# Reworked opening schedule of the attention phase: token normalisation split over two engines, first value block transposed on the tensor engine, second unit's projection reordered

A Trainium2 kernel in raw Bass for eight cores, reviewed for correctness before it was run.

## The reference

~~~python
import numpy as np
import jax
import jax.numpy as jnp
def _softmax(x, axis=-1):
    return jax.nn.softmax(x, axis=axis)
def _gelu(x):
    return jax.nn.gelu(x, approximate=True)
def _silu(x):
    return jax.nn.silu(x)
def _sigmoid(x):
    return jax.nn.sigmoid(x)
def _layernorm(x, axis=-1, eps=1e-5):
    m = jnp.mean(x, axis=axis, keepdims=True)
    v = jnp.var(x, axis=axis, keepdims=True)
    return (x - m) / jnp.sqrt(v + eps)
def _scatter_add(tgt, idx, src, axis=0):
    return tgt.at[idx].add(src)
def _segment_sum(src, seg, n):
    return jax.ops.segment_sum(src, seg, n)
kernel_name = 'mk_sandwich_d1_jaxref_2048_8c7254'
def setup_inputs(seed: int = 0):
    np.random.seed(seed)
    _w = jnp.asarray
    def _L0_attn_setup():
        import jax, jax.numpy as jnp
        import numpy as np
        HIDDEN = 2048
        HEADS = 16
        HEAD_DIM = HIDDEN // HEADS
        NEG = -10000000000.0
        key = jax.random.key(seed)
        k1, k2, k3 = jax.random.split(key, 3)
        x = jax.random.normal(k1, (2, 2048, HIDDEN), dtype=jnp.float32)
        w_qkv = jax.random.normal(k2, (HIDDEN, 3 * HIDDEN), dtype=jnp.float32) / np.sqrt(HIDDEN)
        w_out = jax.random.normal(k3, (HIDDEN, HIDDEN), dtype=jnp.float32) / np.sqrt(HIDDEN)
        return {'x': x, 'w_qkv': w_qkv, 'w_out': w_out}
    _L0_attn_in = _L0_attn_setup()
    def _L0_ffn_setup():
        import jax, jax.numpy as jnp
        import numpy as np
        NUM_EXPERTS = 8
        RANK = 16
        TOP_K = 2
        SCALING = 32.0 / RANK
        IN_F = 2048
        OUT_F = 2048
        key = jax.random.key(seed)
        k1, k2, k3, k4, k5 = jax.random.split(key, 5)
        B, T = (4, 2048)
        x = jax.random.normal(k1, (B, T, IN_F), dtype=jnp.float32)
        bound_w = 1.0 / np.sqrt(IN_F)
        weight = jax.random.uniform(k2, (OUT_F, IN_F), jnp.float32, -bound_w, bound_w)
        lora_A = jax.random.uniform(k3, (NUM_EXPERTS, RANK, IN_F), jnp.float32, -bound_w, bound_w)
        lora_B = 0.02 * jax.random.normal(k4, (NUM_EXPERTS, OUT_F, RANK), dtype=jnp.float32)
        router_w = jax.random.uniform(k5, (NUM_EXPERTS, IN_F), jnp.float32, -bound_w, bound_w)
        return {'x': x, 'weight': weight, 'lora_A': lora_A, 'lora_B': lora_B, 'router_w': router_w}
    _L0_ffn_in = _L0_ffn_setup()
    _d = {
        "L0_attn_x": _L0_attn_in["x"],
        "L0_attn_w_qkv": _L0_attn_in["w_qkv"],
        "L0_attn_w_out": _L0_attn_in["w_out"],
        "L0_ffn_weight": _L0_ffn_in["weight"],
        "L0_ffn_lora_A": _L0_ffn_in["lora_A"],
        "L0_ffn_lora_B": _L0_ffn_in["lora_B"],
        "L0_ffn_router_w": _L0_ffn_in["router_w"],
    }
    _x0 = _d["L0_attn_x"]
    _d["L0_attn_x"] = jax.random.normal(jax.random.fold_in(jax.random.key(seed), 1), (8, 2048, 2048), dtype=_x0.dtype)
    del _x0
    return _d
def reference(L0_attn_x, L0_attn_w_qkv, L0_attn_w_out, L0_ffn_weight, L0_ffn_lora_A, L0_ffn_lora_B, L0_ffn_router_w):
    def _L0_attn_ref(x, w_qkv, w_out):
        import jax, jax.numpy as jnp
        import numpy as np
        HIDDEN = 2048
        HEADS = 16
        HEAD_DIM = HIDDEN // HEADS
        NEG = -10000000000.0
        b, s, _ = x.shape
        qkv = x @ w_qkv
        qkv = qkv.reshape(b, s, 3, HEADS, HEAD_DIM)
        q, k, v = (qkv[:, :, 0], qkv[:, :, 1], qkv[:, :, 2])
        scale = jnp.sqrt(jnp.float32(HEAD_DIM)).astype(x.dtype)
        q = q / scale
        scores = jnp.einsum('bqhd,bkhd->bhqk', q, k)
        causal_mask = jnp.arange(s)[:, None] >= jnp.arange(s)[None, :]
        scores = jnp.where(causal_mask[None, None], scores, NEG)
        attn = jax.nn.softmax(scores, axis=-1)
        out = jnp.einsum('bhqk,bkhd->bqhd', attn, v).reshape(b, s, HIDDEN)
        return out @ w_out
    def _L0_ffn_ref(x, weight, lora_A, lora_B, router_w):
        import jax, jax.numpy as jnp
        import numpy as np
        NUM_EXPERTS = 8
        RANK = 16
        TOP_K = 2
        SCALING = 32.0 / RANK
        IN_F = 2048
        OUT_F = 2048
        B, T, D = x.shape
        N = B * T
        base = jnp.einsum('btd,od->bto', x, weight)
        logits = jnp.einsum('btd,ed->bte', x, router_w)
        probs = jax.nn.softmax(logits, axis=-1)
        topk_vals, topk_idx = jax.lax.top_k(probs, TOP_K)
        topk_vals = topk_vals / topk_vals.sum(axis=-1, keepdims=True)
        w_dense = jnp.zeros((N, NUM_EXPERTS), dtype=x.dtype).at[jnp.arange(N)[:, None], topk_idx.reshape(N, TOP_K)].set(topk_vals.reshape(N, TOP_K))
        x_flat = x.reshape(N, D)
        Ax = jnp.einsum('nd,erd->ner', x_flat, lora_A)
        expert_out = jnp.einsum('ner,ne,eor->no', Ax, w_dense, lora_B) * SCALING
        return base + expert_out.reshape(B, T, OUT_F)
    x = L0_attn_x
    x = x + _layernorm(_L0_attn_ref(_layernorm(x, axis=-1), L0_attn_w_qkv, L0_attn_w_out), axis=-1)
    x = x + _layernorm(_L0_ffn_ref(_layernorm(x, axis=-1), L0_ffn_weight, L0_ffn_lora_A, L0_ffn_lora_B, L0_ffn_router_w), axis=-1)
    return x
~~~

## The kernel before

This version passed the check below.

Parts that the change does not touch are left out, as marked.

~~~python
import numpy as np
import ml_dtypes
import concourse.bass as bass
import concourse.mybir as mybir
from concourse.bass_utils import run_bass_kernel_spmd
from contextlib import ExitStack
F32 = mybir.dt.float32
BF16 = mybir.dt.bfloat16
AF = mybir.ActivationFunctionType
ALU = mybir.AluOpType
AX = mybir.AxisListType
S = 2048
D = 2048
H = 16
DH = 128
NT = 16
NCH = 16
EXP_BIAS = -20.0
EPS = 1e-5
QSCALE = float(1.0 / np.sqrt(128.0))
UNITS = []
for _b in range(4):
# ... lines 23 to 27 left out
NU = len(UNITS)
AT = {u: i for i, u in enumerate(UNITS)}
# ... lines 30 to 32 left out
RING = 20
# ... lines 34 to 38 left out
def score_bank(x):
    return (4, 5)[x % 2] if x >= SC0[NU - 1] or x < 8 else (4, 5, 2)[x % 3]
def score_bank_before(x):
    for y in range(x - 1, max(x - 6, -1), -1):
        if score_bank(y) == score_bank(x):
            return y + 1
    return 0
def av_bank(a):
    if a in (5, 7):
        return 7
    return 6 if a >= 4 * (NU - 1) - 1 or a % 2 == 0 else 3
STEPS_UNIT = 12
STEPS_LAST = 12
LN_STEPS = {(1, 10): (4, 0), (1, 11): (4, 1), (2, 0): (5, 0), (2, 1): (5, 1),
            (2, 3): (6, 0), (2, 4): (6, 1), (2, 6): (7, 0), (2, 7): (7, 1)}
X_FIRST = {(1, 4): 4, (1, 7): 5, (1, 10): 6, (2, 1): 7, (2, 5): 8, (2, 8): 9,
           (3, 0): 10, (3, 2): 11, (4, 0): 12, (4, 2): 13, (5, 0): 14, (5, 3): 15}
X_NORM = {(1, 7): 4, (1, 10): 5, (2, 1): 6, (2, 4): 7, (2, 8): 8, (2, 11): 9,
          (3, 2): 10, (3, 5): 11, (4, 2): 12, (4, 5): 13, (5, 2): 14, (5, 5): 15}
X_SECOND = {(1, 5): 4, (1, 8): 5, (1, 11): 6, (2, 2): 7, (2, 6): 8, (2, 9): 9,
            (3, 1): 10, (3, 3): 11, (4, 1): 12, (4, 3): 13, (5, 1): 14, (5, 4): 15}
def done_at(i, k):
    if i in (0, 2):
        return k - 9 if k >= 9 else None
    if i == 4:
        return {5: 0, 7: 1, 11: 2}.get(k)
    return k // 4 if k % 4 == 3 else None
def qkv_bank(g):
    return (0, 1, 3)[g % 3] if g < 3 or 6 <= g < 9 else g % 2
def steps(i):
    return STEPS_LAST if i == NU else STEPS_UNIT
def scores_at(i, k):
    if i < 1:
        return []
    n = SC0[i] - SC0[i - 1]
    return [j for j in range(n) if j * 10 // n == k]
def av_at(i, k):
    out = []
    if i >= 2 and k == 0:
        out.append((i - 2, 3))
    if 1 <= i and 9 <= k <= 11:
        out.append((i - 1, k - 9))
    return out
PE_TILES = 8
VW = 144
def build_program():
    nc = bass.Bass("TRN2", target_bir_lowering=False,
                   dynamic_dma_scratch_size=16384)
    x_in = nc.dram_tensor("x", [S, D], F32, kind="ExternalInput").ap()
    wqkv = nc.dram_tensor("wqkv", [H, D, 384], F32, kind="ExternalInput").ap()
    w_out = nc.dram_tensor("w_out", [D, D], F32, kind="ExternalInput").ap()
    weightT = nc.dram_tensor("weightT", [D, D], F32, kind="ExternalInput").ap()
    ra_in = nc.dram_tensor("ra", [D, 136], F32, kind="ExternalInput").ap()
    bflat_in = nc.dram_tensor("bflat", [128, D], F32, kind="ExternalInput").ap()
    out = nc.dram_tensor("out", [S, D], F32, kind="ExternalOutput").ap()
# ... lines 94 to 101 left out
    with ExitStack() as st:
        en = st.enter_context
        def sem(name):
            return nc.alloc_semaphore(name)
        R1 = en(nc.sbuf_tensor("R1", [128, 32768], BF16))
        R2 = en(nc.sbuf_tensor("R2", [128, 32768], BF16))
        R3 = en(nc.sbuf_tensor("R3", [128, 38912], BF16))
        cbuf = en(nc.sbuf_tensor("cbuf", [128, 544], mybir.dt.uint8))
        sst = en(nc.sbuf_tensor("sst", [128, 8 * 32], F32))
        srcp = en(nc.sbuf_tensor("srcp", [128, 4], F32))
        PS = en(nc.psum_tensor("PS", [128, 4096], F32))
# ... lines 113 to 115 left out
        EBIAS = scon[:, 0:1]
        EPSC = scon[:, 1:2]
# ... lines 118 to 139 left out
        snm = small[:, 32:34]
        x2s = R1[:, 16384:20480].bitcast(F32)
        ost = [R1[:, 20480:24576].bitcast(F32), R1[:, 24576:28672].bitcast(F32)]
        def bank(n, w=512):
            return PS[:, 512 * n:512 * n + w]
        def tbank(n):
            return PS[:, 512 * n:512 * n + 512].bitcast(BF16)
        def xt_bank(g):
            return (7, 6, 5, 4, 2, 7, 6, 5)[g] if g < 8 else (7, 2)[g % 2]
        def slot(x):
            return expT[:, 512 * (x % RING):512 * (x % RING) + 512]
        ld_const = sem("ld_const")
        ld_x = [[sem("ld_xa%d" % s) for s in range(4)],
                [sem("ld_xb%d" % s) for s in range(4)]]
        ld_w = [[sem("ld_wa0"), sem("ld_wa1")], [sem("ld_wb0"), sem("ld_wb1")]]
        ld_w1 = sem("ld_w1")
        ld_wo = [sem("ld_wo%d" % q) for q in range(4)]
        ld_xr = [sem("ld_xr%d" % s) for s in range(3)]
        ld_wt = sem("ld_wt")
        ld_ra = sem("ld_ra")
        ld_b = sem("ld_b")
        st_out = [sem("st_out0"), sem("st_out1")]
        x_stats = sem("x_stats")
        x_aggr = sem("x_aggr")
        x_log = sem("x_log")
        x_rstd = sem("x_rstd")
        x_shift = sem("x_shift")
        xn_done = [sem("xn_done0"), sem("xn_done1")]
        xt_done = sem("xt_done")
        xt_copied = sem("xt_copied")
        xd_moved = [sem("xd_moved0"), sem("xd_moved1")]
        ones_set = sem("ones_set")
        qkv_done = sem("qkv_done")
        qkv_copied = sem("qkv_copied")
        v_moved = [sem("v_moved0"), sem("v_moved1")]
        sc_done = sem("sc_done")
        exp_done = sem("exp_done")
        mask_done = sem("mask_done")
        av_done = sem("av_done")
        rcp_done = sem("rcp_done")
        att_done = sem("att_done")
        at_moved = [sem("at_moved0"), sem("at_moved1")]
        op_done = sem("op_done")
        wo_dead = sem("wo_dead")
# ... lines 184 to 217 left out
        def mv(s):
            return sst[:, 32 * s + 24:32 * s + 26]
        def mean(s):
            return sst[:, 32 * s + 24:32 * s + 25]
        def var(s):
            return sst[:, 32 * s + 25:32 * s + 26]
        def lnv(s):
            return sst[:, 32 * s + 26:32 * s + 27]
        def rstd(s):
            return sst[:, 32 * s + 27:32 * s + 28]
        def shift(s):
            return sst[:, 32 * s + 28:32 * s + 29]
        def pair(q):
            return (2, 4, 6)[q % 3]
        def moved(n):
            return 16 * (n // 2 + 1)
        def sp_program(e):
            def load_x(t):
                if t >= 4:
                    e.wait_ge(xn_done[0], t - 3)
                    e.wait_ge(xn_done[1], t - 3)
                for f in range(2):
                    e.dma_start(out=xstage[t % 4][:, 1024 * f:1024 * f + 1024],
                                in_=x_in[128 * t:128 * t + 128,
                                         1024 * f:1024 * f + 1024],
                                max_dma_last_dim=2048).then_inc(ld_x[f][t % 4], 16)
            def turn_tokens(t):
                b, o = t // 4, 128 * (t % 4)
                e.wait_ge(xn_done[0], t + 1)
                e.wait_ge(xn_done[1], t + 1)
                e.dma_start(
                    out=R1[:, 8192 * b:8192 * b + 8192]
                    .rearrange("p (c f) -> p c f", f=512)[:, :, o:o + 128],
                    in_=xln[:, 2048 * (t % 2):2048 * (t % 2) + 2048],
                    transpose=True).then_inc(xd_moved[t % 2], 16)
            def turn_v(i):
                h, b = UNITS[i]
                e.wait_ge(qkv_copied, 3 * i + 3)
                if i == 0:
                    e.wait_ge(ones_set, 1)
                if h >= 2:
                    e.wait_ge(av_done, 4 * (AT[(h - 2, 3)] + 1))
                v = 16 * VW * (h % 2) + VW * 4 * b
                e.dma_start(
                    out=Vaug[:, v:v + 4 * VW]
                    .rearrange("p (k f) -> p k f", f=VW)[:, :, 0:128],
                    in_=VTs[:, 512 * (i % 2):512 * (i % 2) + 512],
                    transpose=True).then_inc(v_moved[i % 2], 16)
            def turn_att(i):
                h, b = UNITS[i]
                e.wait_ge(att_done, 4 * i + 4)
                if b >= 2:
                    e.wait_ge(xn_done[0], NT)
                    e.wait_ge(xn_done[1], NT)
                e.dma_start(
                    out=R2[:].rearrange("p (t f) -> p t f", f=2048)
# ... lines 274 to 283 left out
            def turn_x2(t):
                e.wait_ge(x2n_done, t + 1)
                if t < 2:
                    e.wait_ge(wo_dead, t + 1)
                else:
                    e.wait_ge(ff_done, 4 * (t - 2) + 4)
                e.dma_start(
                    out=x2T[t % 2].rearrange("p (c f) -> p c f", f=128),
                    in_=xln2[t % 2], transpose=True).then_inc(x2_moved[t % 2], 16)
            def store(t):
                e.wait_ge(o_done, 2 * t + 2)
                e.dma_start(out=out[128 * t:128 * t + 128, :], in_=ost[t % 2]
                            ).then_inc(st_out[t % 2], 16)
            e.dma_start(out=cbuf[:], in_=consts_t.ap()).then_inc(ld_const, 16)
            for t in range(4):
                load_x(t)
            e.wait_ge(ld_w1, 16)
            load_x(4)
            load_x(5)
            turn_v(0)
            for t in range(6, 10):
                load_x(t)
            turn_v(1)
            turn_att(0)
            load_x(10)
            load_x(11)
            turn_tokens(8)
            load_x(12)
            turn_tokens(9)
            load_x(13)
            turn_v(2)
            turn_att(1)
            turn_tokens(10)
            load_x(14)
            turn_tokens(11)
            load_x(15)
            turn_v(3)
            turn_att(2)
            turn_tokens(12)
            turn_tokens(13)
            turn_v(4)
            turn_att(3)
            turn_tokens(14)
            turn_tokens(15)
            for i in range(6, NU + 1):
                turn_v(i - 1)
                if i == NU:
                    e.wait_ge(qkv_done, 3 * (AT[(14, 3)] + 1))
                    for q in range(3):
                        load_xr(q)
# ... lines 334 to 344 left out
            for f in range(4):
                if f < 3:
                    e.wait_ge(last_act, f + 2)
                else:
                    e.wait_ge(last_dve, 1)
                e.dma_start(out=out[128 * (NT - 1):128 * NT, 512 * f:512 * f + 512],
                            in_=ost[1][:, 512 * f:512 * f + 512]
                            ).then_inc(st_out[1], 16)
            e.wait_ge(st_out[0], 16 * 8)
            e.wait_ge(st_out[1], 16 * 11)
        def pool_program(e):
            def load_head(h, hh, sem, a=0, b=1024):
                w = 6144 * (h % 2) + 3072 * hh + 3 * a
                e.dma_start(
                    out=wbf[:, w:w + 3 * (b - a)]
                    .rearrange("p (x f) -> p x f", f=384),
                    in_=wqkv[h, 1024 * hh + a:1024 * hh + b, :]
                    .rearrange("(x p) f -> p x f", p=128)).then_inc(sem, 16)
            def load_out(q):
                for f in range(4):
                    e.dma_start(
                        out=R1[:, 8192 * q:8192 * q + 8192]
                        .rearrange("p (x f) -> p x f", f=2048)
                        [:, :, 512 * f:512 * f + 512],
                        in_=w_out[512 * q:512 * q + 512, 512 * f:512 * f + 512]
                        .rearrange("(x p) f -> p x f", p=128)
                    ).then_inc(ld_wo[q], 16)
            def mask(i, u):
                _, b = UNITS[i]
                x = SC0[i] + 4 * b + u
                e.wait_ge(exp_done, x + 1)
                d = slot(x)[:, 128 * u:128 * u + 128]
                e.tensor_tensor(d, d, stri, ALU.mult).then_inc(mask_done)
            e.wait_ge(ld_x[0][1], 16)
            load_head(0, 0, ld_w[0][0])
            load_head(0, 1, ld_w[1][0])
            load_head(1, 0, ld_w[0][1])
            load_head(1, 1, ld_w1, 0, 512)
            load_head(1, 1, ld_w[1][1], 512, 1024)
            e.wait_ge(ld_const, 16)
            for i in range(NU + 1):
                if i >= 1:
                    for u in range(4):
                        mask(i - 1, u)
                if i == NU:
                    break
                h, b = UNITS[i]
                if b == 3 and h + 2 < H:
                    e.wait_ge(qkv_done, 3 * (i + 1))
                    load_head(h + 2, 0, ld_w[0][h % 2])
                    load_head(h + 2, 1, ld_w[1][h % 2])
                if h == H - 1:
                    e.wait_ge(qkv_done, 3 * (i + 1))
                    load_out(b)
            for hh in range(2):
                if hh == 0:
                    e.wait_ge(av_done, 4 * NU)
                else:
                    e.wait_ge(at_moved[0], moved(NU - 2))
                    e.wait_ge(at_moved[1], moved(NU - 1))
                for f in range(4):
                    e.dma_start(
# ... lines 407 to 414 left out
            e.dma_start(out=sra.rearrange("p (x f) -> p x f", f=136),
                        in_=ra_in.rearrange("(x p) f -> p x f", p=128)
                        ).then_inc(ld_ra, 16)
            e.wait_ge(x2_moved[0], moved(0))
            for f in range(4):
                e.dma_start(out=sbf[:, 512 * f:512 * f + 512],
                            in_=bflat_in[:, 512 * f:512 * f + 512]
                            ).then_inc(ld_b, 16)
        def pe_program(e):
            def token_transposes(g):
                t, f = g // 2, g % 2
                e.wait_ge(xn_done[f], t + 1)
                if g >= 8:
                    e.wait_ge(xt_copied, g - 1)
                elif g >= 5:
                    e.wait_ge(xt_copied, g - 4)
                to = tbank(xt_bank(g))
                for j in range(8):
                    c = 2048 * (t % 2) + 1024 * f + 128 * j
                    ins = e.transpose(to[:, 128 * j:128 * j + 128],
                                      xln[:, c:c + 128], sid)
                ins.then_inc(xt_done)
            def project(i, k):
                h, b = UNITS[i]
                m = k // 4
                g = 3 * i + m
                if k == 0:
                    e.wait_ge(ld_w[0][h % 2], 16 * (h // 2 + 1))
                    if b >= 2:
                        e.wait_ge(xd_moved[0], moved(4 * b + 2 - PE_TILES))
                        e.wait_ge(xd_moved[1], moved(4 * b + 3 - PE_TILES))
                if k == 2:
                    e.wait_ge(ld_w[1][h % 2], 16 * (h // 2 + 1))
                    if h == 1:
                        e.wait_ge(ld_w1, 16)
                if k % 4 == 0:
                    e.wait_ge(qkv_copied, g - 1)
                to = bank(qkv_bank(g))
                for c in range(4 * (k % 4), 4 * (k % 4) + 4):
                    w = 6144 * (h % 2) + 384 * c + 128 * m
                    x = 8192 * b + 512 * c
                    ins = e.matmul(to, wbf[:, w:w + 128], R1[:, x:x + 512],
                                   start=(c == 0), stop=(c == 15))
                if k % 4 == 3:
                    ins.then_inc(qkv_done)
            def part(to, m, c, x, n, o=0):
                return e.matmul(to[:, o:o + n], wbf[:, 384 * c + 128 * m:
                                                    384 * c + 128 * m + 128],
                                R1[:, x + 512 * c + o:x + 512 * c + o + n],
                                start=(c == 0), stop=(c == 15))
            def project_first():
                e.wait_ge(xt_copied, 7)
                e.wait_ge(ld_w[0][0], 16)
                for m in range(3):
                    for c in range(8):
                        part(bank(qkv_bank(m)), m, c, 0, 512)
                e.wait_ge(xt_copied, 8)
                e.wait_ge(ld_w[1][0], 16)
                for m in range(3):
                    for c in range(8, NCH):
                        ins = part(bank(qkv_bank(m)), m, c, 0, 512)
                    ins.then_inc(qkv_done)
            def project_third(k):
                t, m = 4 + k // 3, k % 3
                if k < 2:
                    e.wait_ge(qkv_copied, 5 + m)
                if k == 2:
                    e.wait_ge(att_done, 4)
                if m == 0:
                    e.wait_ge(xt_copied, 2 * t + 1)
                for c in range(NCH):
                    if c == 8 and m == 0:
                        e.wait_ge(xt_copied, 2 * t + 2)
                    ins = part(bank(qkv_bank(6 + m)), m, c, 8192, 128,
                               128 * (t - 4))
                if t == 7:
                    ins.then_inc(qkv_done)
            def project_fifth(k):
                m = 2 if k >= 8 else (k // 2) % 2
                g = 12 + m
                o, n = (0, 512) if k >= 8 else (256 * (k // 4), 256)
                if k in (0, 2, 8):
                    e.wait_ge(qkv_copied, g - 1)
                if k in (0, 4):
                    e.wait_ge(xd_moved[0], moved(k // 2))
                    e.wait_ge(xd_moved[1], moved(k // 2 + 1))
                cs = range(4 * (k - 8), 4 * (k - 8) + 4) if k >= 8 else \
                    range(8 * (k % 2), 8 * (k % 2) + 8)
                for c in cs:
                    ins = part(bank(qkv_bank(g)), m, c, 16384, n, o)
                if k in (5, 7, 11):
                    ins.then_inc(qkv_done)
            def score(i, j):
                h, b = UNITS[i]
                x = SC0[i] + j
                if j == 0:
                    e.wait_ge(qkv_copied, 3 * i + 2)
                before = score_bank_before(x)
                if before:
                    e.wait_ge(exp_done, before)
                o = 128 * max(j - 4 * b, 0)
                kq = 2048 * (h % 2) + 128 * j
                q = 512 * (i % 2)
                e.matmul(bank(score_bank(x))[:, o:512], Kb[:, kq:kq + 128],
                         Qr[:, q + o:q + 512], start=True, stop=True
                         ).then_inc(sc_done)
            def attend(i, u):
                h, b = UNITS[i]
                a = 4 * i + u
                last = 4 * b + u
                e.wait_ge(v_moved[i % 2], moved(i))
                e.wait_ge(exp_done, SC0[i] + last + 1)
                e.wait_ge(mask_done, a + 1)
                if a >= 4 * (NU - 1) - 1:
                    e.wait_ge(att_done, a)
                elif a >= 2:
                    e.wait_ge(att_done, a - 1)
                to = bank(av_bank(a))
                for j in range(last + 1):
                    v = 16 * VW * (h % 2) + VW * j
                    ins = e.matmul(to[:, 0:129],
                                   slot(SC0[i] + j)[:, 128 * u:128 * u + 128],
                                   Vaug[:, v:v + 129],
                                   start=(j == 0), stop=(j == last))
                ins.then_inc(av_done)
            def heads_turned(b):
                n = AT[(15, b)]
                e.wait_ge(at_moved[n % 2], moved(n))
                e.wait_ge(at_moved[(n - 1) % 2], moved(n - 1))
            def out_project(t, c, f):
                return e.matmul(bank(4 * (t % 2) + f),
                                R2[:, 2048 * t + 128 * c:
                                   2048 * t + 128 * c + 128],
                                R1[:, 2048 * c + 512 * f:
                                   2048 * c + 512 * f + 512],
                                start=(c == 0), stop=(c == 15))
            e.wait_ge(ld_const, 16)
            for g in range(6):
                token_transposes(g)
            for j in range(6):
                e.matmul(bank(0), sid, xln[:, 0:512], start=True, stop=True)
            token_transposes(6)
            token_transposes(7)
            project_first()
            for i in range(1, NU + 1):
                for k in range(steps(i)):
                    if i == 2:
                        for j in scores_at(i, k):
                            score(i - 1, j)
                        for n, u in av_at(i, k):
                            attend(n, u)
                        project_third(k)
                        if (i, k) in LN_STEPS:
                            t, f = LN_STEPS[i, k]
                            token_transposes(2 * t + f)
                        continue
                    elif i == 4:
                        project_fifth(k)
                    elif i < NU:
                        project(i, k)
                    else:
                        if k == 0:
                            e.wait_ge(qkv_copied, 3 * NU)
                            e.wait_ge(exp_done, SC0[NU - 1])
                            e.wait_ge(att_done, 4 * (NU - 2) + 2)
                            heads_turned(0)
                        if k % 4 == 0:
                            e.wait_ge(ld_wo[k // 4], 64)
                        for f in range(4):
                            out_project(0, k, f)
                    for j in scores_at(i, k):
                        score(i - 1, j)
                    for n, u in av_at(i, k):
                        attend(n, u)
                    if (i, k) in LN_STEPS:
                        t, f = LN_STEPS[i, k]
                        token_transposes(2 * t + f)
            e.wait_ge(exp_done, SC0[NU])
            for c in range(12):
                out_project(1, c, 0)
            attend(NU - 1, 3)
            for c in range(12):
# ... lines 597 to 626 left out
            def feed(t, f):
                q = 2 * t + f // 2
                if f % 2 == 0:
                    if q >= 3:
                        e.wait_ge(o_done, q - 2)
                    else:
                        e.wait_ge(x2_done, 2 * NT - 2 if q == 0 else 2 * NT)
                to = bank(pair(q) + f % 2)
                for c in range(NCH):
# ... lines 636 to 651 left out
            def turn_u(t):
                e.wait_ge(u_done, t + 1)
                e.transpose(tbank(1)[:, 0:128], su, sid).then_inc(ut_done)
            def feed_experts(t, f):
                q = 2 * t + f // 2
# ... lines 657 to 659 left out
            e.wait_ge(ld_wt, 128)
            e.wait_ge(x2_moved[0], moved(0))
            feed(0, 0)
            feed(0, 1)
# ... lines 664 to 671 left out
            for t in range(1, NT):
                e.wait_ge(x2_moved[t % 2], moved(t))
                route(t)
                feed(t, 0)
# ... lines 676 to 683 left out
        def dve_program(e):
            def x_first(t):
                e.wait_ge(ld_x[0][t % 4], 16 * (t // 4 + 1))
                for f in range(2):
                    e.bn_stats(bn(t % 2, f),
                               xstage[t % 4][:, 512 * f:512 * f + 512])
            def x_second(t):
                e.wait_ge(ld_x[1][t % 4], 16 * (t // 4 + 1))
                for f in range(2, 4):
                    ins = e.bn_stats(bn(t % 2, f),
                                     xstage[t % 4][:, 512 * f:512 * f + 512])
                ins.then_inc(x_stats)
                e.wait_ge(x_stats, t + 1)
                e.bn_aggr(mv(t % 2), bns(t % 2)).then_inc(x_aggr)
            def x_norm(t):
                e.wait_ge(x_aggr, t + 1)
                e.wait_ge(x_rstd, t + 1)
                if t >= 4:
                    e.tensor_scalar(shift(t % 2), mean(t % 2), rstd(t % 2), -1.0,
                                    ALU.mult, ALU.mult).then_inc(x_shift)
                if t >= 2:
                    if t - 2 < PE_TILES:
                        e.wait_ge(xt_done, 2 * (t - 2) + 2)
                    else:
                        e.wait_ge(xd_moved[t % 2], moved(t - 2 - PE_TILES))
                for f in range(2 if t < 4 else 1):
                    d = 2048 * (t % 2) + 1024 * f
                    e.tensor_scalar(xln[:, d:d + 1024],
                                    xstage[t % 4][:, 1024 * f:1024 * f + 1024],
                                    mean(t % 2), rstd(t % 2),
                                    ALU.subtract, ALU.mult).then_inc(xn_done[f])
            def copy_projection(i, m):
                h, b = UNITS[i]
                g = 3 * i + m
                e.wait_ge(qkv_done, g + 1)
                if m == 0:
                    if i >= 2:
                        e.wait_ge(sc_done, SC0[i - 1])
                    e.tensor_scalar(Qr[:, 512 * (i % 2):512 * (i % 2) + 512],
                                    bank(qkv_bank(g)), QSCALE, None, ALU.mult
                                    ).then_inc(qkv_copied)
                elif m == 1:
                    if h >= 2:
                        e.wait_ge(sc_done, SC0[AT[(h - 2, 3)] + 1])
                    k = 2048 * (h % 2) + 512 * b
                    e.tensor_copy(Kb[:, k:k + 512], bank(qkv_bank(g))
                                  ).then_inc(qkv_copied)
                else:
                    if i >= 2:
                        e.wait_ge(v_moved[i % 2], moved(i - 2))
                    e.tensor_copy(VTs[:, 512 * (i % 2):512 * (i % 2) + 512],
                                  bank(qkv_bank(g))).then_inc(qkv_copied)
            def norm_att(i, u):
                a = 4 * i + u
                r = a % 4
                e.wait_ge(av_done, a + 1)
                e.reciprocal(srcp[:, r:r + 1], bank(av_bank(a))[:, 128:129]
                             ).then_inc(rcp_done)
                e.wait_ge(rcp_done, a + 1)
                if i >= 2:
                    e.wait_ge(at_moved[i % 2], moved(i - 2))
                d = 512 * (i % 2) + 128 * u
                e.tensor_scalar(att[:, d:d + 128], bank(av_bank(a))[:, 0:128],
                                srcp[:, r:r + 1], None, ALU.mult
                                ).then_inc(att_done)
            e.memset(Vaug.rearrange("p (k f) -> p k f", f=VW)[:, :, 128:129], 1.0
                     ).then_inc(ones_set)
            x_first(0)
            x_second(0)
# ... lines 753 to 770 left out
            def o_statistics(t):
# ... lines 772 to 780 left out
                e.tensor_scalar(shift(s), mean(s), rstd(s), -1.0, ALU.mult,
                                ALU.mult).then_inc(o_shift)
            def o_apply(t):
                s = 2 + t % 2
                for hf in range(2):
                    q = 2 * t + hf
                    e.wait_ge(xs_done, q + 1)
                    e.scalar_tensor_tensor(
                        R2[:, 2048 * t + 1024 * hf:2048 * t + 1024 * hf + 1024],
                        bank(4 * (t % 2) + 2 * hf, 1024), rstd(s), xr[q % 3],
                        ALU.mult, ALU.add).then_inc(x2_done)
            def n_statistics(t):
                s = 4 + t % 2
# ... lines 794 to 800 left out
            def n_norm(t):
# ... lines 802 to 806 left out
                else:
                    e.wait_ge(x2_moved[t % 2], moved(t - 2))
                e.tensor_scalar(xln2[t % 2], R2[:, 2048 * t:2048 * t + 2048],
                                mean(s), rstd(s), ALU.subtract, ALU.mult
# ... lines 811 to 828 left out
            def f_shifts(t):
# ... lines 830 to 832 left out
                e.tensor_scalar(shift(s), mean(s), rstd(s), -1.0, ALU.mult,
                                ALU.mult).then_inc(f_shift)
            def f_apply(t):
                s = 6 + t % 2
                if t >= 2:
                    e.wait_ge(st_out[t % 2], 16 * (t // 2))
                for hf in range(2):
                    e.wait_ge(rs_done, 2 * t + hf + 1)
                    e.scalar_tensor_tensor(
                        ost[t % 2][:, 1024 * hf:1024 * hf + 1024],
                        bank(pair(2 * t + hf), 1024), rstd(s),
                        x2s[:, 1024 * hf:1024 * hf + 1024],
                        ALU.mult, ALU.add).then_inc(o_done)
            def route(t):
                e.wait_ge(aux_done, t + 1)
                e.max(stop8, bank(1)[:, 0:8]).then_inc(rt_step)
                e.wait_ge(rt_step, 7 * t + 1)
                e.tensor_scalar(snm[:, 0:1], stop8[:, 0:1], -1.0, None,
                                ALU.mult).then_inc(rt_step)
                e.tensor_scalar(ssel, bank(1)[:, 0:8], stop8[:, 1:2], None,
                                ALU.is_ge).then_inc(rt_step)
            def weigh(t):
                e.wait_ge(rt_step, 7 * t + 3)
                e.wait_ge(e8_done, t + 1)
                e.tensor_tensor(sw8, se8, ssel, ALU.mult).then_inc(rt_step)
                e.wait_ge(rt_step, 7 * t + 4)
                e.reduce_sum(snm[:, 1:2], sw8, axis=AX.X).then_inc(rt_step)
# ... lines 860 to 867 left out
                e.tensor_tensor(
                    su.rearrange("p (e r) -> p e r", r=16),
                    bank(1)[:, 8:136].rearrange("p (e r) -> p e r", r=16),
                    sw8.unsqueeze(2).broadcast_to([128, 8, 16]),
                    ALU.mult).then_inc(u_done)
            e.wait_ge(op_done, 4 * NT)
            for t in range(NT):
# ... lines 875 to 895 left out
            for f in range(3):
                e.scalar_tensor_tensor(
                    ost[t % 2][:, 512 * f:512 * f + 512],
                    bank(pair(2 * t + f // 2) + f % 2), rstd(6 + t % 2),
                    R2[:, 2048 * t + 512 * f:2048 * t + 512 * f + 512],
                    ALU.mult, ALU.add).then_inc(last_sum)
            e.wait_ge(last_act, 1)
            e.tensor_tensor(ost[t % 2][:, 1536:2048], x2s[:, 1536:2048],
                            R2[:, 2048 * t + 1536:2048 * t + 2048],
                            ALU.add).then_inc(last_dve)
        def act_program(e):
            def x_root(t):
                s = t % 2
                e.wait_ge(x_aggr, t + 1)
                e.activation(lnv(s), var(s), AF.Ln, bias=EPSC, scale=1.0
                             ).then_inc(x_log)
                e.wait_ge(x_log, t + 1)
                e.activation(rstd(s), lnv(s), AF.Exp, scale=-0.5
                             ).then_inc(x_rstd)
            def x_half(t):
                s = t % 2
                e.wait_ge(x_shift, t - 3)
                if t - 2 < PE_TILES:
                    e.wait_ge(xt_done, 2 * (t - 2) + 2)
                else:
                    e.wait_ge(xd_moved[s], moved(t - 2 - PE_TILES))
                e.activation(xln[:, 2048 * s + 1024:2048 * s + 2048],
                             xstage[t % 4][:, 1024:2048], AF.Identity,
                             bias=shift(s), scale=rstd(s)).then_inc(xn_done[1])
            def copy_tokens(g):
                t, f = g // 2, g % 2
                b, o = t // 4, 128 * (t % 4)
                e.wait_ge(xt_done, g + 1)
                e.activation(
                    R1[:, 8192 * b:8192 * b + 8192]
                    .rearrange("p (c f) -> p c f", f=512)
                    [:, 8 * f:8 * f + 8, o:o + 128],
                    tbank(xt_bank(g)).rearrange("p (c f) -> p c f", f=128),
                    AF.Copy).then_inc(xt_copied)
            def exponential(i, j):
                _, b = UNITS[i]
                x = SC0[i] + j
                e.wait_ge(sc_done, x + 1)
                if x >= RING:
                    e.wait_ge(av_done, 4 * (unit_of_tile(x - RING) + 1))
                o = 128 * max(j - 4 * b, 0)
                e.activation(slot(x)[:, o:512], bank(score_bank(x))[:, o:512],
                             AF.Exp, bias=EBIAS, scale=1.0).then_inc(exp_done)
            e.wait_ge(ld_const, 16)
            e.activation(small_one, EPSC, AF.Ln, bias=EPSC, scale=1.0)
            x_root(0)
            for t in range(4):
                copy_tokens(2 * t)
                if t < 3:
                    x_root(t + 1)
                copy_tokens(2 * t + 1)
            for i in range(NU + 1):
                for k in range(steps(i)):
                    for j in scores_at(i, k):
                        exponential(i - 1, j)
                    if (i, k) in X_NORM:
                        x_half(X_NORM[i, k])
                    if (i, k) in X_SECOND:
                        x_root(X_SECOND[i, k])
                    if (i, k) in LN_STEPS:
                        t, f = LN_STEPS[i, k]
                        copy_tokens(2 * t + f)
            def o_root(t):
                s = 2 + t % 2
                e.wait_ge(o_aggr, t + 1)
                e.activation(lnv(s), var(s), AF.Ln, bias=EPSC, scale=1.0
                             ).then_inc(o_log)
                e.wait_ge(o_log, t + 1)
                e.activation(rstd(s), lnv(s), AF.Exp, scale=-0.5
                             ).then_inc(o_rstd)
            def n_root(t):
                s = 4 + t % 2
# ... lines 973 to 975 left out
                e.wait_ge(n_log, t + 1)
                e.activation(rstd(s), lnv(s), AF.Exp, scale=-0.5
                             ).then_inc(n_rstd)
            def f_root(t):
# ... lines 980 to 1042 left out
_NC_CACHE = {}
# ... lines 1044 to 1071 left out
~~~

## The change

The change shortens the start of the kernel. The scalar engine now normalises the second half of every token tile, including the first four, and its roots and halves get their own tables `X_ROOT` and `X_HALF`. The first V block is turned by four PE transposes and a scalar-engine copy into `Vaug` instead of a DMA transpose. Unit 1 is projected in an order that needs only the first half of head 1's weights until step 4, so the split load and `ld_w1` go away.

~~~diff
--- before.py
+++ after.py
@@ -48,20 +48,24 @@
         return 7
     return 6 if a >= 4 * (NU - 1) - 1 or a % 2 == 0 else 3
 STEPS_UNIT = 12
 STEPS_LAST = 12
-LN_STEPS = {(1, 10): (4, 0), (1, 11): (4, 1), (2, 0): (5, 0), (2, 1): (5, 1),
-            (2, 3): (6, 0), (2, 4): (6, 1), (2, 6): (7, 0), (2, 7): (7, 1)}
-X_FIRST = {(1, 4): 4, (1, 7): 5, (1, 10): 6, (2, 1): 7, (2, 5): 8, (2, 8): 9,
-           (3, 0): 10, (3, 2): 11, (4, 0): 12, (4, 2): 13, (5, 0): 14, (5, 3): 15}
-X_NORM = {(1, 7): 4, (1, 10): 5, (2, 1): 6, (2, 4): 7, (2, 8): 8, (2, 11): 9,
-          (3, 2): 10, (3, 5): 11, (4, 2): 12, (4, 5): 13, (5, 2): 14, (5, 5): 15}
-X_SECOND = {(1, 5): 4, (1, 8): 5, (1, 11): 6, (2, 2): 7, (2, 6): 8, (2, 9): 9,
-            (3, 1): 10, (3, 3): 11, (4, 1): 12, (4, 3): 13, (5, 1): 14, (5, 4): 15}
+LN_STEPS = {(1, 10): (4, 0), (1, 11): (4, 1), (2, 1): (5, 0), (2, 2): (5, 1),
+            (2, 4): (6, 0), (2, 5): (6, 1), (2, 7): (7, 0), (2, 8): (7, 1)}
+X_FIRST = {(1, 5): 4, (1, 9): 5, (2, 0): 6, (2, 1): 7, (2, 3): 8, (2, 6): 9,
+           (3, 0): 10, (3, 4): 11, (4, 0): 12, (4, 4): 13, (5, 0): 14, (5, 4): 15}
+X_SECOND = {(1, 6): 4, (1, 10): 5, (2, 0): 6, (2, 2): 7, (2, 5): 8, (2, 7): 9,
+            (3, 1): 10, (3, 5): 11, (4, 1): 12, (4, 5): 13, (5, 1): 14, (5, 5): 15}
+X_NORM = {(1, 8): 4, (1, 11): 5, (2, 2): 6, (2, 4): 7, (2, 7): 8, (2, 11): 9,
+          (3, 3): 10, (3, 7): 11, (4, 3): 12, (4, 7): 13, (5, 3): 14, (5, 7): 15}
+X_ROOT = {(1, 7): 4, (1, 10): 5, (2, 1): 6, (2, 4): 7, (2, 7): 8, (2, 9): 9,
+          (3, 2): 10, (3, 6): 11, (4, 2): 12, (4, 6): 13, (5, 2): 14, (5, 6): 15}
+X_HALF = {(1, 8): 4, (1, 11): 5, (2, 2): 6, (2, 5): 7, (2, 8): 8, (2, 11): 9,
+          (3, 3): 10, (3, 7): 11, (4, 3): 12, (4, 7): 13, (5, 3): 14, (5, 7): 15}
 def done_at(i, k):
     if i in (0, 2):
         return k - 9 if k >= 9 else None
-    if i == 4:
+    if i in (1, 4):
         return {5: 0, 7: 1, 11: 2}.get(k)
     return k // 4 if k % 4 == 3 else None
 def qkv_bank(g):
     return (0, 1, 3)[g % 3] if g < 3 or 6 <= g < 9 else g % 2
@@ -151,9 +155,8 @@
         ld_const = sem("ld_const")
         ld_x = [[sem("ld_xa%d" % s) for s in range(4)],
                 [sem("ld_xb%d" % s) for s in range(4)]]
         ld_w = [[sem("ld_wa0"), sem("ld_wa1")], [sem("ld_wb0"), sem("ld_wb1")]]
-        ld_w1 = sem("ld_w1")
         ld_wo = [sem("ld_wo%d" % q) for q in range(4)]
         ld_xr = [sem("ld_xr%d" % s) for s in range(3)]
         ld_wt = sem("ld_wt")
         ld_ra = sem("ld_ra")
@@ -170,8 +173,10 @@
         xd_moved = [sem("xd_moved0"), sem("xd_moved1")]
         ones_set = sem("ones_set")
         qkv_done = sem("qkv_done")
         qkv_copied = sem("qkv_copied")
+        vt_done = sem("vt_done")
+        vt_copied = sem("vt_copied")
         v_moved = [sem("v_moved0"), sem("v_moved1")]
         sc_done = sem("sc_done")
         exp_done = sem("exp_done")
         mask_done = sem("mask_done")
@@ -230,8 +235,10 @@
         def pair(q):
             return (2, 4, 6)[q % 3]
         def moved(n):
             return 16 * (n // 2 + 1)
+        def v_landed(i):
+            return 16 * (i // 2 + i % 2)
         def sp_program(e):
             def load_x(t):
                 if t >= 4:
                     e.wait_ge(xn_done[0], t - 3)
@@ -252,10 +259,8 @@
                     transpose=True).then_inc(xd_moved[t % 2], 16)
             def turn_v(i):
                 h, b = UNITS[i]
                 e.wait_ge(qkv_copied, 3 * i + 3)
-                if i == 0:
-                    e.wait_ge(ones_set, 1)
                 if h >= 2:
                     e.wait_ge(av_done, 4 * (AT[(h - 2, 3)] + 1))
                 v = 16 * VW * (h % 2) + VW * 4 * b
                 e.dma_start(
@@ -296,28 +301,24 @@
                             ).then_inc(st_out[t % 2], 16)
             e.dma_start(out=cbuf[:], in_=consts_t.ap()).then_inc(ld_const, 16)
             for t in range(4):
                 load_x(t)
-            e.wait_ge(ld_w1, 16)
-            load_x(4)
-            load_x(5)
-            turn_v(0)
-            for t in range(6, 10):
+            e.wait_ge(qkv_copied, 1)
+            for t in range(4, 9):
                 load_x(t)
             turn_v(1)
             turn_att(0)
-            load_x(10)
-            load_x(11)
+            for t in range(9, 12):
+                load_x(t)
             turn_tokens(8)
             load_x(12)
             turn_tokens(9)
-            load_x(13)
             turn_v(2)
             turn_att(1)
             turn_tokens(10)
-            load_x(14)
             turn_tokens(11)
-            load_x(15)
+            for t in range(13, NT):
+                load_x(t)
             turn_v(3)
             turn_att(2)
             turn_tokens(12)
             turn_tokens(13)
@@ -352,14 +353,13 @@
                             ).then_inc(st_out[1], 16)
             e.wait_ge(st_out[0], 16 * 8)
             e.wait_ge(st_out[1], 16 * 11)
         def pool_program(e):
-            def load_head(h, hh, sem, a=0, b=1024):
-                w = 6144 * (h % 2) + 3072 * hh + 3 * a
+            def load_head(h, hh, sem):
+                w = 6144 * (h % 2) + 3072 * hh
                 e.dma_start(
-                    out=wbf[:, w:w + 3 * (b - a)]
-                    .rearrange("p (x f) -> p x f", f=384),
-                    in_=wqkv[h, 1024 * hh + a:1024 * hh + b, :]
+                    out=wbf[:, w:w + 3072].rearrange("p (x f) -> p x f", f=384),
+                    in_=wqkv[h, 1024 * hh:1024 * hh + 1024, :]
                     .rearrange("(x p) f -> p x f", p=128)).then_inc(sem, 16)
             def load_out(q):
                 for f in range(4):
                     e.dma_start(
@@ -378,10 +378,9 @@
             e.wait_ge(ld_x[0][1], 16)
             load_head(0, 0, ld_w[0][0])
             load_head(0, 1, ld_w[1][0])
             load_head(1, 0, ld_w[0][1])
-            load_head(1, 1, ld_w1, 0, 512)
-            load_head(1, 1, ld_w[1][1], 512, 1024)
+            load_head(1, 1, ld_w[1][1])
             e.wait_ge(ld_const, 16)
             for i in range(NU + 1):
                 if i >= 1:
                     for u in range(4):
@@ -423,8 +422,10 @@
         def pe_program(e):
             def token_transposes(g):
                 t, f = g // 2, g % 2
                 e.wait_ge(xn_done[f], t + 1)
+                if g == 8:
+                    e.wait_ge(vt_copied, 1)
                 if g >= 8:
                     e.wait_ge(xt_copied, g - 1)
                 elif g >= 5:
                     e.wait_ge(xt_copied, g - 4)
@@ -444,10 +445,8 @@
                         e.wait_ge(xd_moved[0], moved(4 * b + 2 - PE_TILES))
                         e.wait_ge(xd_moved[1], moved(4 * b + 3 - PE_TILES))
                 if k == 2:
                     e.wait_ge(ld_w[1][h % 2], 16 * (h // 2 + 1))
-                    if h == 1:
-                        e.wait_ge(ld_w1, 16)
                 if k % 4 == 0:
                     e.wait_ge(qkv_copied, g - 1)
                 to = bank(qkv_bank(g))
                 for c in range(4 * (k % 4), 4 * (k % 4) + 4):
@@ -462,9 +461,9 @@
                                                     384 * c + 128 * m + 128],
                                 R1[:, x + 512 * c + o:x + 512 * c + o + n],
                                 start=(c == 0), stop=(c == 15))
             def project_first():
-                e.wait_ge(xt_copied, 7)
+                e.wait_ge(xt_copied, 6)
                 e.wait_ge(ld_w[0][0], 16)
                 for m in range(3):
                     for c in range(8):
                         part(bank(qkv_bank(m)), m, c, 0, 512)
@@ -472,8 +471,33 @@
                 e.wait_ge(ld_w[1][0], 16)
                 for m in range(3):
                     for c in range(8, NCH):
                         ins = part(bank(qkv_bank(m)), m, c, 0, 512)
+                    ins.then_inc(qkv_done)
+            def turn_first_v():
+                e.wait_ge(qkv_copied, 3)
+                for u in range(4):
+                    ins = e.transpose(tbank(7)[:, 128 * u:128 * u + 128],
+                                      VTs[:, 128 * u:128 * u + 128], sid)
+                ins.then_inc(vt_done)
+            def project_second(k):
+                m = 2 if k >= 8 else (k // 2) % 2
+                if k == 0:
+                    e.wait_ge(qkv_copied, 2)
+                    e.wait_ge(ld_w[0][1], 16)
+                if k == 4:
+                    e.wait_ge(ld_w[1][1], 16)
+                if k == 8:
+                    e.wait_ge(qkv_copied, 4)
+                cs = range(4 * (k - 8), 4 * (k - 8) + 4) if k >= 8 else \
+                    range(8 * (k // 4) + 4 * (k % 2), 8 * (k // 4) + 4 * (k % 2) + 4)
+                to = bank(qkv_bank(3 + m))
+                for c in cs:
+                    w = 6144 + 384 * c + 128 * m
+                    ins = e.matmul(to, wbf[:, w:w + 128],
+                                   R1[:, 512 * c:512 * c + 512],
+                                   start=(c == 0), stop=(c == 15))
+                if k in (5, 7, 11):
                     ins.then_inc(qkv_done)
             def project_third(k):
                 t, m = 4 + k // 3, k % 3
                 if k < 2:
@@ -521,9 +545,13 @@
             def attend(i, u):
                 h, b = UNITS[i]
                 a = 4 * i + u
                 last = 4 * b + u
-                e.wait_ge(v_moved[i % 2], moved(i))
+                if i == 0:
+                    e.wait_ge(ones_set, 1)
+                    e.wait_ge(vt_copied, 1)
+                else:
+                    e.wait_ge(v_moved[i % 2], v_landed(i))
                 e.wait_ge(exp_done, SC0[i] + last + 1)
                 e.wait_ge(mask_done, a + 1)
                 if a >= 4 * (NU - 1) - 1:
                     e.wait_ge(att_done, a)
@@ -557,9 +585,11 @@
             token_transposes(7)
             project_first()
             for i in range(1, NU + 1):
                 for k in range(steps(i)):
-                    if i == 2:
+                    if i == 1:
+                        project_second(k)
+                    elif i == 2:
                         for j in scores_at(i, k):
                             score(i - 1, j)
                         for n, u in av_at(i, k):
                             attend(n, u)
@@ -583,8 +613,10 @@
                         for f in range(4):
                             out_project(0, k, f)
                     for j in scores_at(i, k):
                         score(i - 1, j)
+                    if (i, k) == (1, 3):
+                        turn_first_v()
                     for n, u in av_at(i, k):
                         attend(n, u)
                     if (i, k) in LN_STEPS:
                         t, f = LN_STEPS[i, k]
@@ -697,22 +729,19 @@
                 e.bn_aggr(mv(t % 2), bns(t % 2)).then_inc(x_aggr)
             def x_norm(t):
                 e.wait_ge(x_aggr, t + 1)
                 e.wait_ge(x_rstd, t + 1)
-                if t >= 4:
-                    e.tensor_scalar(shift(t % 2), mean(t % 2), rstd(t % 2), -1.0,
-                                    ALU.mult, ALU.mult).then_inc(x_shift)
+                e.tensor_scalar(shift(t % 2), mean(t % 2), rstd(t % 2), -1.0,
+                                ALU.mult, ALU.mult).then_inc(x_shift)
                 if t >= 2:
                     if t - 2 < PE_TILES:
                         e.wait_ge(xt_done, 2 * (t - 2) + 2)
                     else:
                         e.wait_ge(xd_moved[t % 2], moved(t - 2 - PE_TILES))
-                for f in range(2 if t < 4 else 1):
-                    d = 2048 * (t % 2) + 1024 * f
-                    e.tensor_scalar(xln[:, d:d + 1024],
-                                    xstage[t % 4][:, 1024 * f:1024 * f + 1024],
-                                    mean(t % 2), rstd(t % 2),
-                                    ALU.subtract, ALU.mult).then_inc(xn_done[f])
+                d = 2048 * (t % 2)
+                e.tensor_scalar(xln[:, d:d + 1024], xstage[t % 4][:, 0:1024],
+                                mean(t % 2), rstd(t % 2),
+                                ALU.subtract, ALU.mult).then_inc(xn_done[0])
             def copy_projection(i, m):
                 h, b = UNITS[i]
                 g = 3 * i + m
                 e.wait_ge(qkv_done, g + 1)
@@ -728,10 +757,12 @@
                     k = 2048 * (h % 2) + 512 * b
                     e.tensor_copy(Kb[:, k:k + 512], bank(qkv_bank(g))
                                   ).then_inc(qkv_copied)
                 else:
-                    if i >= 2:
-                        e.wait_ge(v_moved[i % 2], moved(i - 2))
+                    if i == 2:
+                        e.wait_ge(vt_done, 1)
+                    elif i > 2:
+                        e.wait_ge(v_moved[i % 2], v_landed(i - 2))
                     e.tensor_copy(VTs[:, 512 * (i % 2):512 * (i % 2) + 512],
                                   bank(qkv_bank(g))).then_inc(qkv_copied)
             def norm_att(i, u):
                 a = 4 * i + u
@@ -913,12 +944,12 @@
                 e.activation(rstd(s), lnv(s), AF.Exp, scale=-0.5
                              ).then_inc(x_rstd)
             def x_half(t):
                 s = t % 2
-                e.wait_ge(x_shift, t - 3)
-                if t - 2 < PE_TILES:
+                e.wait_ge(x_shift, t + 1)
+                if t >= 2 and t - 2 < PE_TILES:
                     e.wait_ge(xt_done, 2 * (t - 2) + 2)
-                else:
+                elif t >= 2:
                     e.wait_ge(xd_moved[s], moved(t - 2 - PE_TILES))
                 e.activation(xln[:, 2048 * s + 1024:2048 * s + 2048],
                              xstage[t % 4][:, 1024:2048], AF.Identity,
                              bias=shift(s), scale=rstd(s)).then_inc(xn_done[1])
@@ -943,24 +974,35 @@
                              AF.Exp, bias=EBIAS, scale=1.0).then_inc(exp_done)
             e.wait_ge(ld_const, 16)
             e.activation(small_one, EPSC, AF.Ln, bias=EPSC, scale=1.0)
             x_root(0)
-            for t in range(4):
+            x_half(0)
+            for t in range(3):
                 copy_tokens(2 * t)
-                if t < 3:
-                    x_root(t + 1)
+                x_root(t + 1)
+                x_half(t + 1)
+                if t == 2:
+                    copy_tokens(6)
                 copy_tokens(2 * t + 1)
+            copy_tokens(7)
             for i in range(NU + 1):
                 for k in range(steps(i)):
                     for j in scores_at(i, k):
                         exponential(i - 1, j)
-                    if (i, k) in X_NORM:
-                        x_half(X_NORM[i, k])
-                    if (i, k) in X_SECOND:
-                        x_root(X_SECOND[i, k])
+                    if (i, k) == (1, 3):
+                        e.wait_ge(vt_done, 1)
+                        e.activation(
+                            Vaug[:, 0:4 * VW].rearrange("p (k f) -> p k f", f=VW)
+                            [:, :, 0:128],
+                            tbank(7)[:, 0:512].rearrange("p (k f) -> p k f", f=128),
+                            AF.Copy).then_inc(vt_copied)
                     if (i, k) in LN_STEPS:
                         t, f = LN_STEPS[i, k]
                         copy_tokens(2 * t + f)
+                    if (i, k) in X_ROOT:
+                        x_root(X_ROOT[i, k])
+                    if (i, k) in X_HALF:
+                        x_half(X_HALF[i, k])
             def o_root(t):
                 s = 2 + t % 2
                 e.wait_ge(o_aggr, t + 1)
                 e.activation(lnv(s), var(s), AF.Ln, bias=EPSC, scale=1.0
~~~

## The check

The check is the build for the chip, then a run in the instruction-level simulator with its race detector on. The run must end, and the outputs must be finite and agree with the reference within bounds. The ways it can end:

A. it passes
B. a data race: two accesses to the same memory (SBUF, PSUM or DRAM) that nothing orders, a PSUM bank conflict among them
C. a semaphore race: a wait that different increments can meet, or an increment or clear that is not ordered with a wait and can change what the wait sees
D. deadlock or hang: instructions wait on each other for ever, whether the build finds the cycle, the simulator stops, or the run times out
E. NaN or inf turns up in an output or on the way
F. wrong values: finite, but they differ from the reference by more than the check allows
G. a read of memory that was never written or still holds another tile's data, or an access out of bounds
H. the build refuses the kernel: no space, an operand or instruction that the hardware rules do not allow, or a check of the builder such as low-precision accumulation
I. the chip stops the program with an error

## The review, before the run

**First V block.** `turn_first_v` waits `qkv_copied >= 3`, so VTs slot 0 is written. It writes bank 7, whose last user was token group g=5. PE already waited `xt_copied >= 8` in `project_first`, so that bank is drained.
- The scalar copy waits `vt_done`. The next bank 7 write is `token_transposes(8)`, which waits `vt_copied`.
- VTs slot 0 is next overwritten by `copy_projection(2, 2)`, which waits `vt_done`.
- `attend(0, u)` waits both `ones_set` and `vt_copied`. The memset also precedes the copy through `qkv_copied`.

**`v_moved` counts.** Without `turn_v(0)`, the even semaphore starts at unit 2. `v_landed` gives 16, 16, 32, 32 for units 1, 2, 3, 4, matching the DMAs. `copy_projection(i, 2)` still waits for the DMA of unit i-2 before the next one on that semaphore can start, so no increments mix.

**Out-of-order token copies.** ACT copies 0, 1, 2, 3, 4, 6, 5, 7. At `xt_copied >= 6`, groups 0, 2, 4 and 6 are in, which are exactly chunks 0–7 of all four tiles. The second half waits for 8.
- Bank reuse at g=5, 6, 7 needs copies 0, 1, 2, which are in order. At g=8 the wait is 7, which includes g=5.
- Copy 6 ahead of copy 5 cannot block: transposes 5 and 6 need only two copies, and `x_half(3)` comes before both.

**Unit 1.** Q fills bank 1 over k=0,1,4,5, K fills bank 0 over k=2,3,6,7, and V fills bank 1 from k=8.
- The waits are 2 at k=0 (g=0 and g=1 drained) and 4 at k=8 (Q of unit 1 drained).
- Increments at 5, 7, 11 match `done_at(1, k)`. Interleaved groups are in different banks, so one start flag cannot clear the other's bits.
- Steps 0–3 use chunks 0–7 and wait `ld_w[0][1]`. Chunks 8–15 start at k=4 with `ld_w[1][1]`.

**Statistics slots.** `x_norm` now increments `x_shift` for every tile, and `x_half` waits t+1.
- `shift(s)` is rewritten only after `x_rstd >= t+1`. On ACT that follows `x_half(t-2)` for every t in the tables, for example root 6 at (2,1) after half 4 at (1,8).
- `rstd(s)` is rewritten after `x_aggr >= t+1`. On DVE that follows `x_norm(t-2)`: second 8 at (2,5) after norm 6 at (2,2), second 9 at (2,7) after norm 7 at (2,4).
- `xn_done[1]` now has one incrementing engine. `load_x` waits both halves, so xstage is free.

**Deadlock, followed by step.**
- Tile 4: root (1,7), norm and half (1,8), transposes (1,10) and (1,11), consumed at (2,0).
- Tile 5: transposed at (2,1) and (2,2), consumed at (2,3).
- Tile 6: transposed at (2,4) and (2,5), consumed at (2,6).
- Tile 7: normalised at (2,4) and (2,5), transposed at (2,7) and (2,8), consumed at (2,9).
- SP: `load_x(8)` needs tile 4. `load_x(9)` needs `qkv_copied` 6, `att_done` 4 (DVE at (2,0)) and tile 5, and is wanted at (2,6).
- SP: `load_x(13)` sits behind `turn_tokens(11)`, tile 11 at (3,7), and is wanted at (4,4).
- `x_norm(12)` at (4,3) needs `turn_tokens(10)`, which waits for tile 10 at (3,3) and `att_done` 8 at (3,0). `x_norm(14)` at (5,3) needs `turn_tokens(12)`, behind `att_done` 12 at (4,0).
- Every edge points backwards.

**Later bank users.** Attend a=5 takes bank 7 at (2,10), after `project_third(9)` waited `xt_copied` 15 and 16. Score tile 8 takes bank 2 in unit 3, after the same wait.

**Numerics.** Tiles 0–3 use `x*rstd + shift` in fp32 for one half, as tiles 4–15 already did.

**Least trusted.** `X_FIRST` and `X_SECOND` both name tile 6 at (2,0). The DVE loop is not shown. It must test `X_FIRST` before `X_SECOND`, or tile 6 would aggregate tile 4's first-half statistics. The old table order and the prologue (`x_first(0)` then `x_second(0)`) both point to the safe order. An unseen use of `v_moved` with the old count would hang, but none is likely.

Chances: A 89, B 3, C 1, D 3, E 0.5, F 2, G 0.5, H 1, I 0.
Forecast: A

## The result

The version passed the check. It also gave the right result on a Trainium2 chip.

## Which parts matter

Each of these was run through the same check:

- the change without its part at lines 561 to 714 (from `if i == 2:`) of the kernel before: deadlocked ("DeadlockException: Deadlock detected! / simulate(): machine quiescent with 5 timeline(s) still parked — deadlock: /   core 0 I-1279: parked on SemWait { wait: SyncWait { sync_type: semaphore, id: 128, ant_name: Some("x_rstd"), wait_mode: sem_ge_imm, wait_value: Some(2), wait_reg: None }, receive_overhead_ns: 11 }")
- the change without its part at lines 732 to 963 (from `if i >= 2:`) of the kernel before: deadlocked ("DeadlockException: Deadlock detected! / simulate(): machine quiescent with 5 timeline(s) still parked — deadlock: /   core 0 I-1291: parked on SemWait { wait: SyncWait { sync_type: semaphore, id: 128, ant_name: Some("x_rstd"), wait_mode: sem_ge_imm, wait_value: Some(3), wait_reg: None }, receive_overhead_ns: 11 }")

## Why

The version passed the simulator check and gave the right result on a chip. Two runs with a part left out decide one point: the two halves of the token normalisation must change together.

**Normalisation split (decided by runs).** In the new code `x_norm(t)` on the vector engine writes `shift`, increments `x_shift`, normalises the first half and increments `xn_done[0]`. `x_half(t)` on the scalar engine waits `e.wait_ge(x_shift, t + 1)` and increments `xn_done[1]`. The prologue calls `x_half(0)` right after `x_root(0)`.

- *Without lines 561 to 714*, the old `x_norm` increments `x_shift` only under `if t >= 4:`. In scalar order come `x_root(0)`, `x_half(0)`, `x_root(1)`. `x_half(0)` waits for `x_shift` 1, so `x_root(1)` never runs. The report shows `x_rstd` parked with `wait_value: Some(2)`. The wait shown with that value is `e.wait_ge(x_rstd, t + 1)` in `x_norm(1)`, so the shift for tile 4 is never reached.
- *Without lines 732 to 963*, the old prologue never calls `x_half` for tiles 0 to 3, while the new `x_norm` fills the first half only. PE stops in `token_transposes(1)` on `xn_done[1]` 1. Scalar order is `copy_tokens(0)`, `x_root(1)`, `copy_tokens(1)`, `copy_tokens(2)`, `x_root(2)`. It stops at `copy_tokens(1)`, which needs `xt_done` 2. `x_norm(2)` then waits for `x_rstd` 3, as reported.

Both runs stop in the prologue. They say nothing about the other edits inside the removed ranges.

The remaining places rest on the code and on the passing run. No slip named below was run.

**First V block.** `turn_first_v` waits `qkv_copied` 3, so VTs slot 0 is full. Bank 7 is free because `project_first` waited `xt_copied` 8. The scalar copy waits `vt_done`, `attend(0, u)` waits `vt_copied`, and `token_transposes(8)`, the next writer of bank 7, does too. Slot 0 is next written by `copy_projection(2, 2)`, which waits `vt_done`. The `g == 8` wait repeats an order that PE already has: `attend(0, 0)` at (1, 9) waits `vt_copied` 1 and comes before `token_transposes(8)` at (1, 10) in PE's program.

**`v_moved` counts.** With `turn_v(0)` gone, the even semaphore counts units 2, 4, … `v_landed` gives 16 and 32 there; `moved` would ask 32 and 48. `attend(2, u)` would then wait for the transpose of unit 4, and `copy_projection(4, 2)`, which must come before it, would also wait for 32. That would be a deadlock.

**Copy order.** The scalar engine copies groups 0, 1, 2, 3, 4, 6, 5, 7. At `xt_copied` 6 the even groups, chunks 0 to 7 of four tiles, are in R1. In the old order the sixth copy was group 5, so the lowered wait would let PE read chunks of tile 3 not yet written.

**Unit 1.** Q takes bank 1 and K bank 0, with their chunk runs interleaved, so neither `start` flag clears the other's bits. V returns to bank 1 behind `e.wait_ge(qkv_copied, 4)`. The increments at steps 5, 7 and 11 match `done_at(1, k)`.

**Reused statistics.** `shift(s)` for tile t+2 is written after `x_rstd` t+3. `x_root(t+2)` follows `x_half(t)` on the scalar engine: root 6 at (2, 1) after half 4 at (1, 8), root 8 at (2, 7) after half 6 at (2, 2).

**Not settled.** The vector engine's main loop is among the lines left out, so the order of `X_FIRST` and `X_SECOND` at (2, 0) is known only through the pass. No timing is shown, so whether the opening became shorter is open.

## On a chip

The chip run was made and was right, so the main question a simulator pass leaves is answered for that run. The Trainium skill, page "PSUM — Partial Sum Buffer", says colliding reads can return wrong data near the edge of an overlap even without an error, so one good run does not replace the ordering by semaphores. Speed on the chip rests on nothing shown.

## The review in hindsight

The forecast A was right. The deciding steps were sound: the `v_landed` values 16, 16, 32, 32 counted against the DMAs that remain, the copy order 0, 1, 2, 3, 4, 6, 5, 7 matched to the wait of 6, and the `vt_copied` waits that PE passes before the next write of bank 7 (the one in `attend(0, 0)` comes first, so the one in `token_transposes(8)` repeats it).

There is one real gap. The section "Deadlock, followed by step" begins with tile 4. The new handshake starts at tile 0, where the scalar engine now blocks on `x_shift` before it can produce the next `x_rstd`, and both runs with a part left out stopped in the prologue, with waits for `x_rstd` 2 and 3 parked: the first for want of `x_shift`, the second for want of `xn_done[1]`. The review did note that `x_norm` increments `x_shift` for every tile, which the prologue needs to go on, but it did not walk `x_root(0)`, `x_half(0)`, `x_root(1)` against `x_norm(0)` and `x_norm(1)`.

It also did not mention the warm-up matmuls that read `xln[:, 0:512]` after `xt_done` reaches 6, the count `x_norm(4)` waits for. That code was there before the change, and it is ordered: `x_norm(4)` also waits `x_rstd` 5, and `x_root(4)` follows `copy_tokens(7)`, which waits `xt_done` 8, an increment PE makes after the warm-up.

The place it trusted least, tile 6 in both tables at (2, 0), lies in the omitted vector loop; naming it as unseen was fair.

## What to carry to other kernels

When work moves from one engine to another, check that every increment the new consumer waits for now comes from the first trip on, and walk the prologue before the steady loop. Both runs with one side of the split removed deadlocked among the first few tiles. The parked wait in such a report may be a consequence: there it was `x_rstd`, while the missing increments were on `x_shift` and on `xn_done[1]`.
